# Shared and routed output-bias matmuls of the routing pass: operands held on two partition ranges, one half of the tokens each

A Trainium2 kernel in raw Bass, reviewed for correctness before it was run.

## The reference

~~~python
import numpy as np
import jax
import jax.numpy as jnp
def _softmax(x, axis=-1):
    return jax.nn.softmax(x, axis=axis)
def _gelu(x):
    return jax.nn.gelu(x, approximate=True)
def _silu(x):
    return jax.nn.silu(x)
def _sigmoid(x):
    return jax.nn.sigmoid(x)
def _layernorm(x, axis=-1, eps=1e-05):
    m = jnp.mean(x, axis=axis, keepdims=True)
    v = jnp.var(x, axis=axis, keepdims=True)
    return (x - m) / jnp.sqrt(v + eps)
def _scatter_add(tgt, idx, src, axis=0):
    return tgt.at[idx].add(src)
def _segment_sum(src, seg, n):
    return jax.ops.segment_sum(src, seg, n)
kernel_name = 'mk_xattn_ffn_d1_seqx_r4_01846d'
def setup_inputs(seed: int=0):
    np.random.seed(seed)
    _w = jnp.asarray
    def _rec_inputs():
        import jax
        import jax.numpy as jnp
        _rk = jax.random.key(seed)
        x = -0.0002928 + 1 * jax.random.normal(jax.random.fold_in(_rk, 1), (8, 512, 256), jnp.float32)
        _lenS = 512 - jax.random.randint(jax.random.fold_in(_rk, 7), (8,), 0, max(1, 512 // 4) + 1, jnp.int32)
        _lenS2 = 512 - jax.random.randint(jax.random.fold_in(_rk, 8), (8,), 0, max(1, 512 // 4) + 1, jnp.int32)
        _ctx_1024P = jax.random.normal(jax.random.fold_in(_rk, 11), (8, 16, 256), jnp.float32)
        _ctx_1024c = jax.random.dirichlet(jax.random.fold_in(_rk, 511), 0.3 * jnp.ones((16,), jnp.float32), (8, 512))
        _ctx_1024t = jnp.einsum('bsk,bkd->bsd', _ctx_1024c, _ctx_1024P)
        _ctx_1024t = _ctx_1024t * jax.lax.rsqrt(jnp.mean(jnp.square(_ctx_1024t)) + 1e-12) * 0.953939
        ctx_1024 = -1.39393e-06 + 0.999914 * (_ctx_1024t + 0.3 * jax.random.normal(jax.random.fold_in(_rk, 611), (8, 512, 256), jnp.float32))
        return (x, ctx_1024)
    x, ctx_1024 = _rec_inputs()
    def _L0_xattn_setup():
        import jax, jax.numpy as jnp
        import numpy as np
        B, S, D, NH = (2, 512, 256, 8)
        DH = D // NH
        EPS = 1e-06
        LN_EPS = 1e-05
        def _mlstm_cell(q, k, v, igate_w, igate_b, fgate_w, fgate_b, ln_scale):
            Slen = q.shape[0]
            ifg = jnp.concatenate([q, k, v], axis=-1)
            ig = (ifg @ igate_w.T + igate_b).T
            fg = (ifg @ fgate_w.T + fgate_b).T
            qh = q.reshape(Slen, NH, DH).transpose(1, 0, 2)
            kh = k.reshape(Slen, NH, DH).transpose(1, 0, 2)
            vh = v.reshape(Slen, NH, DH).transpose(1, 0, 2)
            log_f = jax.nn.log_sigmoid(fg)
            cs = jnp.cumsum(log_f, axis=1)
            fg_mat = cs[:, :, None] - cs[:, None, :]
            mask = jnp.tril(jnp.ones((Slen, Slen), dtype=bool))
            log_fg_mat = jnp.where(mask, fg_mat, -jnp.inf)
            log_D = log_fg_mat + ig[:, None, :]
            max_log_D = jnp.max(log_D, axis=-1, keepdims=True)
            D_mat = jnp.exp(log_D - max_log_D)
            qk = jnp.einsum('hsd,htd->hst', qh, kh) / np.sqrt(DH)
            C = qk * D_mat
            normalizer = jnp.maximum(jnp.abs(C.sum(axis=-1, keepdims=True)), jnp.exp(-max_log_D))
            h = jnp.einsum('hst,htd->hsd', C / (normalizer + EPS), vh)
            h = h.transpose(1, 0, 2).reshape(Slen, D)
            mu = h.mean(axis=-1, keepdims=True)
            var = h.var(axis=-1, keepdims=True)
            return (h - mu) / jnp.sqrt(var + LN_EPS) * ln_scale
        key = jax.random.key(seed)
        ks = jax.random.split(key, 8)
        rnd = lambda k, sh, s=1.0: jax.random.normal(k, sh, dtype=jnp.float32) * s
        return {'q': rnd(ks[0], (B, S, D)), 'k': rnd(ks[1], (B, S, D)), 'v': rnd(ks[2], (B, S, D)), 'igate_w': rnd(ks[3], (NH, 3 * D), 0.02), 'igate_b': jnp.linspace(3.0, 6.0, NH, dtype=jnp.float32), 'fgate_w': rnd(ks[4], (NH, 3 * D), 0.02), 'fgate_b': rnd(ks[5], (NH,), 0.3162278), 'ln_scale': jnp.ones((D,), dtype=jnp.float32)}
    _L0_xattn_all = _L0_xattn_setup()
    _L0_xattn_in = {k: v for k, v in _L0_xattn_all.items() if k in ('igate_w', 'igate_b', 'fgate_w', 'fgate_b', 'ln_scale')}
    del _L0_xattn_all
    def _L0_ffn_setup():
        import jax, jax.numpy as jnp
        import numpy as np
        B, T, C = (2, 256, 256)
        H = 1024
        E_R, E_S, K = (8, 2, 2)
        def _rmsnorm(x, g):
            eps = jnp.finfo(x.dtype).eps
            return x * jax.lax.rsqrt(jnp.mean(x * x, axis=-1, keepdims=True) + eps) * g
        def _experts_mlp(x, g, W1, b1, W2, b2):
            xn = _rmsnorm(x, g)
            h = jnp.einsum('btc,ech->bteh', xn, W1) + b1
            h = jax.nn.gelu(h, approximate=False)
            return jnp.einsum('bteh,ehc->btec', h, W2) + b2
        key = jax.random.key(seed)
        ks = jax.random.split(key, 12)
        s = 0.02
        return {'u': jax.random.normal(ks[0], (B, T, C), dtype=jnp.float32), 'g_shared': jnp.ones((C,), jnp.float32), 'W1_s': jax.random.normal(ks[1], (E_S, C, H), jnp.float32) * s, 'b1_s': jax.random.normal(ks[2], (E_S, H), jnp.float32) * s, 'W2_s': jax.random.normal(ks[3], (E_S, H, C), jnp.float32) * s, 'b2_s': jax.random.normal(ks[4], (E_S, C), jnp.float32) * s, 'g_routed': jnp.ones((C,), jnp.float32), 'W1_r': jax.random.normal(ks[5], (E_R, C, H), jnp.float32) * s, 'b1_r': jax.random.normal(ks[6], (E_R, H), jnp.float32) * s, 'W2_r': jax.random.normal(ks[7], (E_R, H, C), jnp.float32) * s, 'b2_r': jax.random.normal(ks[8], (E_R, C), jnp.float32) * s, 'centroids': jax.random.normal(ks[9], (C, E_R), jnp.float32) * s}
    _L0_ffn_all = _L0_ffn_setup()
    _L0_ffn_in = {k: v for k, v in _L0_ffn_all.items() if k in ('g_shared', 'W1_s', 'b1_s', 'W2_s', 'b2_s', 'g_routed', 'W1_r', 'b1_r', 'W2_r', 'b2_r', 'centroids')}
    del _L0_ffn_all
    return {'x': x, 'ctx_1024': ctx_1024, 'L0_xattn_igate_w': _L0_xattn_in['igate_w'], 'L0_xattn_igate_b': _L0_xattn_in['igate_b'], 'L0_xattn_fgate_w': _L0_xattn_in['fgate_w'], 'L0_xattn_fgate_b': _L0_xattn_in['fgate_b'], 'L0_xattn_ln_scale': _L0_xattn_in['ln_scale'], 'L0_ffn_g_shared': _L0_ffn_in['g_shared'], 'L0_ffn_W1_s': _L0_ffn_in['W1_s'], 'L0_ffn_b1_s': _L0_ffn_in['b1_s'], 'L0_ffn_W2_s': _L0_ffn_in['W2_s'], 'L0_ffn_b2_s': _L0_ffn_in['b2_s'], 'L0_ffn_g_routed': _L0_ffn_in['g_routed'], 'L0_ffn_W1_r': _L0_ffn_in['W1_r'], 'L0_ffn_b1_r': _L0_ffn_in['b1_r'], 'L0_ffn_W2_r': _L0_ffn_in['W2_r'], 'L0_ffn_b2_r': _L0_ffn_in['b2_r'], 'L0_ffn_centroids': _L0_ffn_in['centroids']}
def reference(x, ctx_1024, L0_xattn_igate_w, L0_xattn_igate_b, L0_xattn_fgate_w, L0_xattn_fgate_b, L0_xattn_ln_scale, L0_ffn_g_shared, L0_ffn_W1_s, L0_ffn_b1_s, L0_ffn_W2_s, L0_ffn_b2_s, L0_ffn_g_routed, L0_ffn_W1_r, L0_ffn_b1_r, L0_ffn_W2_r, L0_ffn_b2_r, L0_ffn_centroids):
    import jax
    import jax.numpy as jnp
    def _L0_xattn_ref(q, k, v, igate_w, igate_b, fgate_w, fgate_b, ln_scale):
        import jax, jax.numpy as jnp
        import numpy as np
        B, S, D, NH = (2, 512, 256, 8)
        DH = D // NH
        EPS = 1e-06
        LN_EPS = 1e-05
        def _mlstm_cell(q, k, v, igate_w, igate_b, fgate_w, fgate_b, ln_scale):
            Slen = q.shape[0]
            ifg = jnp.concatenate([q, k, v], axis=-1)
            ig = (ifg @ igate_w.T + igate_b).T
            fg = (ifg @ fgate_w.T + fgate_b).T
            qh = q.reshape(Slen, NH, DH).transpose(1, 0, 2)
            kh = k.reshape(Slen, NH, DH).transpose(1, 0, 2)
            vh = v.reshape(Slen, NH, DH).transpose(1, 0, 2)
            log_f = jax.nn.log_sigmoid(fg)
            cs = jnp.cumsum(log_f, axis=1)
            fg_mat = cs[:, :, None] - cs[:, None, :]
            mask = jnp.tril(jnp.ones((Slen, Slen), dtype=bool))
            log_fg_mat = jnp.where(mask, fg_mat, -jnp.inf)
            log_D = log_fg_mat + ig[:, None, :]
            max_log_D = jnp.max(log_D, axis=-1, keepdims=True)
            D_mat = jnp.exp(log_D - max_log_D)
            qk = jnp.einsum('hsd,htd->hst', qh, kh) / np.sqrt(DH)
            C = qk * D_mat
            normalizer = jnp.maximum(jnp.abs(C.sum(axis=-1, keepdims=True)), jnp.exp(-max_log_D))
            h = jnp.einsum('hst,htd->hsd', C / (normalizer + EPS), vh)
            h = h.transpose(1, 0, 2).reshape(Slen, D)
            mu = h.mean(axis=-1, keepdims=True)
            var = h.var(axis=-1, keepdims=True)
            return (h - mu) / jnp.sqrt(var + LN_EPS) * ln_scale
        return jax.vmap(lambda qq, kk, vv: _mlstm_cell(qq, kk, vv, igate_w, igate_b, fgate_w, fgate_b, ln_scale))(q, k, v)
    def _L0_ffn_ref(u, g_shared, W1_s, b1_s, W2_s, b2_s, g_routed, W1_r, b1_r, W2_r, b2_r, centroids):
        import jax, jax.numpy as jnp
        import numpy as np
        B, T, C = (2, 256, 256)
        H = 1024
        E_R, E_S, K = (8, 2, 2)
        def _rmsnorm(x, g):
            eps = jnp.finfo(x.dtype).eps
            return x * jax.lax.rsqrt(jnp.mean(x * x, axis=-1, keepdims=True) + eps) * g
        def _experts_mlp(x, g, W1, b1, W2, b2):
            xn = _rmsnorm(x, g)
            h = jnp.einsum('btc,ech->bteh', xn, W1) + b1
            h = jax.nn.gelu(h, approximate=False)
            return jnp.einsum('bteh,ehc->btec', h, W2) + b2
        h_s = _experts_mlp(u, g_shared, W1_s, b1_s, W2_s, b2_s).sum(axis=-2)
        scores = jax.nn.sigmoid(u @ centroids)
        gpk, i_topk = jax.lax.top_k(scores, K)
        gk = gpk / scores.sum(axis=-1, keepdims=True)
        routed_all = _experts_mlp(u, g_routed, W1_r, b1_r, W2_r, b2_r)
        routed_topk = jnp.take_along_axis(routed_all, i_topk[..., None], axis=2)
        h_r = (gk[..., None] * routed_topk).sum(axis=-2)
        return u + h_s + h_r
    x = x + _L0_xattn_ref(_layernorm(x, axis=-1), ctx_1024, ctx_1024, L0_xattn_igate_w, L0_xattn_igate_b, L0_xattn_fgate_w, L0_xattn_fgate_b, L0_xattn_ln_scale)
    x = x + _L0_ffn_ref(_layernorm(x, axis=-1), L0_ffn_g_shared, L0_ffn_W1_s, L0_ffn_b1_s, L0_ffn_W2_s, L0_ffn_b2_s, L0_ffn_g_routed, L0_ffn_W1_r, L0_ffn_b1_r, L0_ffn_W2_r, L0_ffn_b2_r, L0_ffn_centroids)
    return x
_drawn_inputs = setup_inputs
def setup_inputs(seed=0):
    import zlib
    import numpy as np
    out = dict(_drawn_inputs(seed))
    spreads = {'L0_xattn_ln_scale': (1.0, 0.2),
     'L0_ffn_g_shared': (1.0, 0.6),
     'L0_ffn_g_routed': (1.0, 0.6)}
    factors = {'L0_ffn_b1_s': 8.0,
     'L0_ffn_b2_s': 5.764,
     'L0_ffn_W1_r': 6.353,
     'L0_ffn_b1_r': 8.0,
     'L0_ffn_W2_r': 6.178,
     'L0_ffn_b2_r': 30.548,
     'L0_ffn_centroids': 7.017}
    for name, (base, spread) in spreads.items():
        noise = np.random.default_rng([zlib.crc32(name.encode()), seed]).standard_normal(out[name].shape)
        drawn = base * np.exp(spread * noise) if base else spread * noise
        out[name] = jnp.asarray(drawn.astype(out[name].dtype))
    for name, factor in factors.items():
        out[name] = (out[name] * factor).astype(out[name].dtype)
    return out
~~~

## The kernel before

This version passed the check below.

Parts that the change does not touch are left out, as marked.

~~~python
import concourse.bass as bass
from concourse import mybir
from contextlib import ExitStack
fp32 = mybir.dt.float32
fp32r = mybir.dt.float32r
bf16 = mybir.dt.bfloat16
i32 = mybir.dt.int32
ALU = mybir.AluOpType
ACT = mybir.ActivationFunctionType
AX = mybir.AxisListType
P = 128
LN_EPS = 1e-5
RMS_EPS = 1.1920928955078125e-07
NORM_EPS = 1e-6
MASKED = -1.0e30
def xattn_moe_kernel(nc, x, ctxt, ig_w, ig_b, fg_w, fg_b, ln_scale, g_s, W1_s, b1_s, W2_s, b2_s,
                     g_r, W1_r, b1_r, W2_r, b2_r, centroids, out):
    B, S, D = x.shape
    NH = ig_w.shape[0]
    DH = D // NH
    J = S // P
    KD = D // P
    HG = NH // KD
    NS, _, HID = W1_s.shape
    NE = W1_r.shape[0]
    M = HID // P
    VW = DH + 1
    HW = HG * VW
    PW = 3 * VW
    VPAD = 2
    C = B * J
    T = 256
    TJ = T // P
    TOPK = 2
    NT = (B * S * TOPK + NE * (T - 1)) // T
    NFULL = B * S * TOPK // T
    HALVES = B * S // P
    RH = (B * S + T) // P
    tj = lambda n: TJ if n < NFULL else TJ // 2
    rows_to = lambda n: sum(tj(m) for m in range(n))
    SCALE = float(DH) ** -0.5
    IG, FG, TR = 0, 32, 64
    NR = 3
    HR = NR * NH
    KE = FG + HR
    CAP = B * S
    XW = D + 4
    REGION = CAP + T
    xs_dram = nc.dram_tensor("sorted_tokens", [NE * REGION + T, XW], fp32).ap()
# ... lines 50 to 54 left out
    with whole:
        def sb(stack, name, shape, dt=fp32):
            return stack.enter_context(nc.sbuf_tensor(name, shape, dt))
        def sem(name):
            return whole.enter_context(nc.semaphore(name))
        psum = [whole.enter_context(nc.psum_tensor(f"bank{i}", [P, 512], fp32)) for i in range(8)]
# ... lines 61 to 65 left out
        WN = KD * HID
        big = [sb(whole, "big_0", [P, 2 * WN]), sb(whole, "big_1", [P, 2 * WN])]
        qcT = sb(whole, "qcT", [P, 2 * KD, S])
        raw = big
        xt = [qcT[:, KD * i:KD * i + KD, :].rearrange("p k s -> p (k s)")[:, 0:TJ * XW].rearrange("p (j d) -> p j d", d=XW)
              for i in range(2)]
# ... lines 72 to 94 left out
        A = lambda name, shape, dt=fp32: sb(stage_a, name, shape, dt)
        identb = A("identb", [P, P], bf16)
        causal = A("causal", [P, P], bf16)
        gate_w = A("gate_w", [P, 2 * KD, KE])
        ig_bias = A("ig_bias", [HR, 1])
        fg_bias = A("fg_bias", [KE, 1])
        negsel = A("negsel", [HR, NH])
        pick_row = A("pick_row", [KE, NH], bf16)
        take_one = A("take_one", [KE, 1])
        take_two = A("take_two", [KE, 1])
        A("space", [P, HG])
        blockmask = A("blockmask", [P, HG, VW])
        lnsc = A("lnsc", [P, D])
        gs_col = A("gs_col", [P, KD])
        cent = A("cent", [P, KD, NE])
        whs = A("whs", [P, NS, 2 * WN], fp32r)
        wls = A("wls", [P, NS, 2 * WN], fp32r)
        b1s = A("b1s", [P, NS, M])
        eps = A("eps", [P, 2])
        spare = big[1][0:KE, :].bitcast(bf16)
        exp_rhs = spare[:, 0:J * NH * P].rearrange("p (j h s) -> p j h s", j=J, h=NH)
        head16 = spare[:, J * NH * P:J * NH * P + S]
        tail16 = spare[:, J * NH * P + S:J * NH * P + 2 * S]
        low16 = spare[:, J * NH * P + 2 * S:J * NH * P + 3 * S]
        rest = big[1][0:KE, 3 * WN // 2:3 * WN // 2 + 2 * S].rearrange("p (n s) -> p n s", s=S)
        b2aug = big[1][0:NE + NS, 2816:2816 + D]
        ends_rhs = A("ends_rhs", [NH, J - 1, NH])
        exp_lhs = A("exp_lhs", [KE, S], bf16)
        ones8 = A("ones8", [TJ * NE, P])
        rows = A("rows", [72, S])
        frow = A("frow", [KE, 3, S])
        cs = frow[0:HR, 0, :]
        gT = frow[0:NE + NS, 1, :]
        zcol = A("zcol", [P, 1])
        vaug = A("vaug", [P, J, NH + VPAD, VW])
        xb = A("xb", [P, J, D])
        cb = A("cb", [P, J, D])
        qn = A("qn", [P, J, D])
        norm_x, norm_u = ((A(f"bn6_{n}", [P, J, 6]), A(f"mv_{n}", [P, J, 2]), A(f"nw_{n}", [P, 5, J])) for n in "xu")
        roots = A("roots", [P, 5, 2, J])
        cols = A("cols", [P, 3 * P])
        earg = A("earg", [P, P])
        eexp = A("eexp", [P, P])
        NPAIR = J * (J - 1) // 2
        state = A("state", [P, KD, J - 1, HW])
        chunk = A("chunk", [P, 2 * NH * P])
        wv = chunk[:, 0:NPAIR * NH * VW].rearrange("p (n h e) -> p n h e", n=NPAIR, h=NH)
        decay = chunk[:, 0:NH * P].rearrange("p (h s) -> p h s", h=NH)
        ct = chunk[:, NH * P:2 * NH * P].rearrange("p (h s) -> p h s", h=NH)
        hn = A("hn", [P, J, NH, VW])
        rnorm = A("rnorm", [P, 3, J * NH])
# ... lines 146 to 154 left out
        NHB = 3
        LAG = 2
        hraw = A("shared_hraw", [P, NHB, S])
        hhi = A("shared_hhi", [P, NHB, S], fp32r)
        hlo = A("shared_hlo", [P, NHB, S], fp32r)
        gw_nat = qcT[0:KE, 0:2, :].rearrange("p a s -> p (a s)")[:, 0:3 * D]
        JE = J * NE
        logits = A("logits", [P, J, NE])
# ... lines 163 to 190 left out
        GATE_LOADS, LOADS = 4, 2 + NS
        PIECES = 2 * WN * NS // S
# ... lines 193 to 197 left out
        PE_W = PIECES // NS
# ... lines 199 to 210 left out
            return W2_s[e, m * P:(m + S // D) * P, :].rearrange("(m p) d -> p m d", p=P)
        with nc.Block() as block:
            @block.sync
            def _(sp):
                sp.dma_start(xb[:, :, :], x_v[0]).then_inc(s_x, 16)
                sp.dma_start(cb[:, :, :], c_v[0]).then_inc(s_c, 16)
            @block.gpsimd
            def _(pool):
                nc.gpsimd.memset(ident[:, :], 0.0)
                nc.gpsimd.memset(negsel[:, :], 0.0)
                nc.gpsimd.memset(causal[:, :], 0.0)
                nc.gpsimd.memset(exp_lhs[:, :], 0.0)
                nc.gpsimd.memset(ones8[:, :], 1.0)
                nc.gpsimd.memset(pick_row[:, :], 0.0)
                nc.gpsimd.memset(rows[:, :], 0.0)
                nc.gpsimd.memset(blockmask[:, :, :], SCALE)
                nc.gpsimd.memset(vaug[:, :, :, :], 1.0)
                nc.gpsimd.memset(zcol[:, :], 0.0)
                nc.gpsimd.memset(gT, 1.0)
                nc.gpsimd.memset(ones[:, :], 1.0)
                nc.gpsimd.memset(tri[:, :], 1.0)
                nc.gpsimd.memset(prior[:, :, :], 1.0)
                nc.gpsimd.memset(absent[:, :], 3.0 * CAP)
                nc.gpsimd.iota(limits[:, :], pattern=[[P, HALVES]], base=0, channel_multiplier=0,
                               allow_small_or_imprecise_dtypes=True)
                nc.gpsimd.iota(pair_no[:, 0:NFULL], pattern=[[1, NFULL]], base=0, channel_multiplier=0,
                               allow_small_or_imprecise_dtypes=True)
                nc.gpsimd.iota(pair_no[:, NFULL:NFULL + 8], pattern=[[1, 4], [0, 2]], base=NFULL, channel_multiplier=0,
                               allow_small_or_imprecise_dtypes=True)
                nc.gpsimd.iota(numbers[:, :], pattern=[[1, NT]], base=0, channel_multiplier=0,
                               allow_small_or_imprecise_dtypes=True)
                nc.gpsimd.iota(expert_no[:, :], pattern=[[1, NE]], base=0, channel_multiplier=0,
                               allow_small_or_imprecise_dtypes=True)
                nc.gpsimd.iota(count[:, :], pattern=[[REGION, NE]], base=0, channel_multiplier=0,
                               allow_small_or_imprecise_dtypes=True)
                nc.gpsimd.iota(first_row[:, :], pattern=[[REGION, NE]], base=0, channel_multiplier=0,
                               allow_small_or_imprecise_dtypes=True)
                nc.gpsimd.iota(token[:, :], pattern=[[P, J]], base=1, channel_multiplier=1,
                               allow_small_or_imprecise_dtypes=True)
                nc.gpsimd.memset(eps[:, 0:1], LN_EPS)
                nc.gpsimd.memset(eps[:, 1:2], RMS_EPS).then_inc(s_const, 1)
# ... lines 252 to 263 left out
                                        base=0, pattern=[[1, NE], [-1, NE]], channel_multiplier=0)
                nc.gpsimd.affine_select(out=blockmask[:, :, :], in_=blockmask[:, :, :], compare_op=ALU.is_ge,
                                        fill=0.0, base=0, pattern=[[-DH, HG], [0, VW]], channel_multiplier=1)
                nc.gpsimd.memset(exp_lhs[0:HR, :], 1.0).then_inc(s_const, 1)
                pool.wait_ge(s_const, 2)
                for r in range(1, NR):
                    nc.gpsimd.affine_select(out=negsel[:, :], in_=negsel[:, :], compare_op=ALU.not_equal, fill=-1.0,
                                            base=-r * NH, pattern=[[-1, NH]], channel_multiplier=1)
                    nc.gpsimd.affine_select(out=pick_row[:, :], in_=pick_row[:, :], compare_op=ALU.not_equal, fill=1.0,
                                            base=-FG - r * NH, pattern=[[-1, NH]], channel_multiplier=1
                                            ).then_inc(s_const, 1)
                    pool.wait_ge(s_const, 2 + r)
                nc.gpsimd.affine_select(out=blockmask[:, :, :], in_=blockmask[:, :, :], compare_op=ALU.is_ge,
                                        fill=0.0, base=DH - 1, pattern=[[DH, HG], [0, VW]], channel_multiplier=-1)
                nc.gpsimd.tensor_copy(identb[:, :], ident[:, :])
            @block.vector
            def _(dve):
                nc.vector.memset(gw_nat, 0.0).then_inc(s_cpre, 1)
                nc.vector.memset(take_one[:, :], -1.0)
                nc.vector.memset(take_two[:, :], -1.0).then_inc(s_take, 1)
                dve.wait_ge(s_take, 1)
                for at in (IG, FG):
                    nc.vector.memset(take_one[at:at + NH, :], 0.0)
                    nc.vector.memset(take_two[at:at + 2 * NH, :], 0.0)
            @block.scalar
            def _(sc):
                sc.wait_ge(s_cpre, 1)
                with nc.allow_non_contiguous_dma(reason="small transposed vectors"):
                    for at, w in ((IG, ig_w), (FG, fg_w)):
                        sc.dma_start(gw_nat[at:at + HR, :], w.unsqueeze(0).to_broadcast([NR, NH, 3 * D])).then_inc(s_gate, 16)
                    for dst, v in ((ig_bias[0:HR, :], ig_b), (fg_bias[FG:KE, :], fg_b)):
                        sc.dma_start(dst, v.rearrange("(r h o) -> r h o", r=1, o=1).to_broadcast([NR, NH, 1])).then_inc(s_gate, 16)
        s_zero, ends_known, tables_known = sem("s_zero"), sem("ends_at_ready"), sem("tables_known")
        s_fill, s_scat, s_base_out = sem("s_fill"), sem("s_scat"), sem("s_base_out")
        s_b2 = sem("s_b2")
        minus_exp, chain_r, picked, counted, counts_read = (
            sem(n) for n in ("minus_exp", "chain_r", "picked", "counted", "counts_read"))
        slots_ready, gT_done, gT_ready = (sem(n) for n in ("slots_ready", "gT_done", "gT_ready"))
        absent_ready, absent_turned, absent_least, absent_spread, chain_z = (
            sem(n) for n in ("absent_ready", "absent_turned", "absent_least", "absent_spread", "chain_z"))
# ... lines 304 to 318 left out
        OWN_FRONT, OWN_BACK, OWN_ROUTE = 24, 38, 23
        EH = NH // 2 + 1
        U = NS * M
        NW = (J - 1) * (J - 1) * NH
        START = "f f f f w w w f f w w f f S w w w 0 w w 0 w w 1 w w g 1 w 2 w g 2 3 3 g T T T V V g g V W h g u g u X g".split()
        FIRST = "S 0 U 0 1 A U 1 F U Q 2 U F 2 B U P 3 U 3 D G M T E U T U T R V U V U V U R U W U X C U c".split()
        ORDER = "S 0 L H Y 0 U 1 A U 1 F U Q 2 U F 2 B U P 3 U 3 D U G M T E U T U Z T U Z R V U V U V U R U W U X C U c".split()
        ORDER_6 = "S 0 L H Y 0 U 1 A U 1 U Q 2 U 2 B U P 3 U 3 D U T E U T T U V U V V U W U X U U U U".split()
        assert ORDER.count("U") == U and ORDER_6.count("U") == U and FIRST.count("U") + START.count("u") == U and START.count("w") == PIECES
        att_bank, up_bank, down_bank = psum[0:4], psum[4:6], psum[6:8]
        def banks(b, j):
            return psum[4:8] if b == 0 and j % 2 else att_bank
        def passes(engine, parts):
            backs, fronts, routes = {}, {}, {}
# ... lines 333 to 379 left out
            def end(self):
                assert self.k == self.n, self.k
        with nc.Block() as block:
            @block.sync
            def _(sp):
                def load(dst, src, b, signal):
                    sp.dma_start(dst[:, :, :], src[b]).then_inc(signal, 16)
                with nc.allow_non_contiguous_dma(reason="small transposed vectors"):
                    sp.dma_start(gs_col[:, :], g_s.rearrange("(k p) -> p k", p=P)).then_inc(s_gs, 16)
                for n in range(PE_W):
                    sp.dma_start(slots_w[n], w_piece(n)).then_inc(s_wload, 16)
                for n in range(PE_W, PIECES - 1):
                    sp.dma_start(slots_w[n], w_piece(n)).then_inc(s_wload_1, 16)
                with nc.allow_non_contiguous_dma(reason="small transposed vectors"):
                    sp.dma_start(lnsc[:, :], ln_scale.rearrange("(o d) -> o d", o=1).to_broadcast([P, D])).then_inc(s_load, 16)
                    sp.dma_start(cent[:, :, :], centroids.rearrange("(k p) e -> p k e", p=P)).then_inc(s_load, 16)
                    for e in range(NS):
                        sp.dma_start(b1s[:, e, :], b1_s[e, :].rearrange("(m p) -> p m", p=P)).then_inc(s_load, 16)
                sp.dma_start(b2aug[0:NE, :], b2_r[:, :]).then_inc(s_b2, 16)
                sp.dma_start(b2aug[NE:NE + NS, :], b2_s[:, :]).then_inc(s_b2, 16)
                sp.wait_ge(q_ready, 1)
                load(xb, x_v, 1, s_x)
                sp.wait_ge(s_wls, 1)
                sp.dma_start(slots_w[PIECES - 1], w_piece(PIECES - 1)).then_inc(s_wlast, 16)
                sp.wait_ge(state_done, 1)
                load(cb, c_v, 1, s_c)
                sp.wait_ge(s_wls, PIECES - 1)
                load(xr, x_v, 0, s_xr)
                for b in range(1, B):
                    if b > 1:
                        sp.wait_ge(q_ready, b)
                        load(xb, x_v, b, s_x)
                        sp.wait_ge(state_done, b)
                        load(cb, c_v, b, s_c)
                    sp.wait_ge(x1_ready, b)
                    load(xr, x_v, b, s_xr)
                sp.wait_ge(s_zero, 1)
                sp.dma_start(xs_dram[NE * REGION:NE * REGION + T, :].rearrange("(p j) d -> p j d", j=TJ), zeros).then_inc(s_fill, 16)
# ... lines 418 to 427 left out
            def _(pool):
# ... lines 429 to 455 left out
                for j in range(J):
                    last = nc.gpsimd.tensor_copy(exp_rhs[FG:KE, j, :, :],
                                                 pick_row[FG:KE, :].unsqueeze(2).to_broadcast([HR, NH, P]))
                last.then_inc(s_const, 1)
                pool.wait_ge(s_const, 6)
# ... lines 461 to 473 left out
            def _(sc):
                def front(b):
# ... lines 476 to 478 left out
                    for j in range(J):
                        sc.wait_ge(tr_done, J * b + j + 1)
                        nc.scalar.copy(qcT[:, :, j * P:(j + 1) * P],
                                       att_bank[j][:, :].rearrange("p (k s) -> p k s", s=P)).then_inc(qcT_ready, 1)
                    yield
                    yield
                    sc.wait_ge(gates_done, b + 1)
                    if b == 0:
                        sc.wait_ge(s_gate, 16 * GATE_LOADS)
                    f = frow[FG:KE]
                    own.done(nc.scalar.activation(f[:, 0, :], att_bank[3][FG:KE, :], ACT.Abs,
                                                  bias=fg_bias[FG:KE, :]))
                    own.done(nc.scalar.activation(f[:, 1, :], f[:, 0, :], ACT.Exp, scale=-1.0))
                    nc.scalar.activation(f[:, 0, :], f[:, 1, :], ACT.Ln, bias=1.0).then_inc(logsig_ready, 1)
# ... lines 493 to 495 left out
                    sc.wait_ge(rows_ready, b + 1)
                    nc.scalar.copy(head16, rows[0:KE, :]).then_inc(head_ready, 1)
                    sc.wait_ge(earg_ready, b + 1)
                    nc.scalar.activation(eexp[:, :], earg[:, :], ACT.Exp).then_inc(eexp_ready, 1)
                    yield
                    sc.wait_ge(rest_ready, b + 1)
                    nc.scalar.copy(exp_lhs[FG:KE, :], rest[FG:KE, 1, :])
                    sc.wait_ge(low_ready, b + 1)
                    if b == 0:
# ... lines 505 to 510 left out
                def back(b):
# ... lines 512 to 528 left out
                    for k in range(KD):
                        last = nc.scalar.copy(unT[:, k, :], att_bank[k][:, :])
                    last.then_inc(unT_ready, 1)
                    yield
                    yield
                def unit(b, k):
                    sc.wait_ge(up_done, U * b + k + 1)
                    if b == 0 and k == 0:
                        sc.wait_ge(s_load, 16 * LOADS)
                    if k >= NHB:
                        sc.wait_ge(unit_done, U * b + k - NHB + 1)
                    nc.scalar.activation(hraw[:, k % NHB, :], up_bank[k % 2][:, :], ACT.Gelu,
                                         bias=b1s[:, k // M, k % M:k % M + 1]).then_inc(gelu_done, 1)
                    sc.wait_ge(gelu_done, U * b + k + 1)
                    nc.scalar.copy(hhi[:, k % NHB, :], hraw[:, k % NHB, :]).then_inc(hhi_ready, 1)
                def finish(b):
                    sc.wait_ge(fin_ready, b + 1)
                    sc.dma_start(out_v[b], base[:, :, :]).then_inc(s_base_out, 16)
                def route(b):
                    sc.wait_ge(logit_read, b + 1)
                    nc.scalar.activation(prob[:, :, :], logits[:, :, :], ACT.Exp, scale=-1.0).then_inc(minus_exp, 1)
                    yield
                    yield
                    yield
                    sc.wait_ge(gT_done, b + 1)
                    nc.scalar.copy(gT[0:NE, :], att_bank[1][0:NE, :]).then_inc(gT_ready, 1)
                    yield
                    yield
                    yield
                    yield
                def split(n):
                    if n == 0:
                        sc.wait_ge(s_gs, 16)
                        sc.wait_ge(s_wload, 16 * PE_W)
                    if n == PE_W:
                        sc.wait_ge(s_wload_1, 16 * (PIECES - 1 - PE_W))
                    if n == PIECES - 1:
                        sc.wait_ge(s_wlast, 16)
                    if n % PE_W < KD * HID // S:
                        k = n % PE_W // (HID // S)
                        nc.scalar.activation(piece(whs, n), slots_w[n], ACT.Copy, scale=gs_col[:, k:k + 1]).then_inc(s_whs, 1)
                    else:
                        nc.scalar.copy(piece(whs, n), slots_w[n]).then_inc(s_whs, 1)
                def hand_over(b):
                    sc.wait_ge(unT_ready, b + 1)
                    nc.scalar.copy(xhs[:, :, :], unT[:, :, :]).then_inc(xhs_ready, 1)
                passes(sc, {"front": front, "back": back, "unit": unit, "hand_over": hand_over, "split": split, "idle": lambda: None,
                            "base": lambda b: None, "finish": finish, "late": lambda b: None, "route": route})
            @block.vector
            def _(dve):
# ... lines 579 to 600 left out
                def gate_weights():
                    dve.wait_ge(s_gwT, 1)
                    pv = psum[4][:, 0:3 * KD * KE].rearrange("p (n g) -> p n g", g=KE)
                    nc.vector.tensor_copy(gate_w[:, :, :], pv[:, 0:2 * KD, :]).then_inc(s_cpre, 1)
                    dve.wait_ge(s_cpre, 2)
# ... lines 606 to 615 left out
                def front(b):
# ... lines 617 to 629 left out
                    dve.wait_ge(own_act, 2 * b + 1)
                    f = frow[FG:KE]
                    own.done(ts(f[:, 2, :], att_bank[3][FG:KE, :], fg_bias[FG:KE, :], 0.0, ALU.add, ALU.min))
                    yield
                    dve.wait_ge(logsig_ready, b + 1)
                    own.done(tt(f[:, 2, :], f[:, 2, :], f[:, 0, :], ALU.subtract))
                    own.done(nc.vector.tensor_tensor_scan(cs[:, :], zcol[FG:KE, :].to_broadcast([HR, S]),
                                                          f[:, 2, :], 0.0, ALU.add, ALU.add))
                    own.done(stt(rows[FG:KE, :], att_bank[3][IG:IG + HR, :], ig_bias[:, :], cs[:, :],
                                 ALU.add, ALU.subtract))
                    own.done(nc.vector.tensor_tensor_scan(rows[0:HR, :], rows[FG:KE, :], rows[FG:KE, :],
                                                          -3.0e38, ALU.max, ALU.max))
                    tt(rows[TR:TR + NH, :], cs[0:NH, :], rows[0:NH, :], ALU.add).then_inc(rows_ready, 1)
# ... lines 643 to 647 left out
                    own.done(nc.vector.tensor_copy(cols[:, 0:J * 72 + (J - 1) * NH],
                                                   att_bank[3][:, 0:J * 72 + (J - 1) * NH]))
                    cv = cols[:, 0:J * 72].rearrange("p (j r) -> p j r", r=72)
                    nm = cols[:, J * 72:J * 72 + (J - 1) * NH].rearrange("p (j h) -> p j h", h=NH)
# ... lines 652 to 659 left out
                    dve.wait_ge(head_ready, b + 1)
                    own.done(stt(rest[:, 0, :], head16, take_one[:, :], rows[0:KE, :], ALU.mult, ALU.add))
                    own.done(nc.vector.tensor_copy(tail16, rest[:, 0, :]))
                    own.done(stt(rest[:, 1, :], tail16, take_two[:, :], rest[:, 0, :], ALU.mult, ALU.add))
# ... lines 664 to 675 left out
                def back(b):
# ... lines 677 to 680 left out
                    for g in range(KD):
                        last = tt(state[:, g, :, :], att_bank[2 + g][:, 0:(J - 1) * HW].rearrange("p (j c) -> p j c", c=HW),
                                  bm, ALU.mult)
                    last.then_inc(state_ready, 1)
# ... lines 685 to 913 left out
            def _(pe):
                mm, tr = nc.tensor.matmul, nc.tensor.transpose
                def front(b):
# ... lines 917 to 922 left out
                    if b > 1:
                        pe.wait_ge(hn_ready, J * b)
                        pe.wait_ge(gT_ready, b - 1)
                    for j in range(J):
                        for k in range(KD):
# ... lines 928 to 945 left out
                    mm(att_bank[3][:, J * 72:J * 72 + (J - 1) * NH], ones8[0:NH, :],
                       ends_rhs[:, :, :].rearrange("p j h -> p (j h)"), start=True, stop=True).then_inc(cols_done, 1)
                    yield
                    yield
                def back(b):
                    if b > 0:
                        pe.wait_ge(logit_read, b)
                    for j in range(J - 1):
                        pe.wait_ge(wv_ready, (J - 1) * b + j + 1)
                        for g in range(KD):
                            for i in range(j + 1):
                                last = mm(att_bank[2 + g][:, j * HW:(j + 1) * HW], cb[:, i, g * P:(g + 1) * P],
                                          wv[:, j * (j + 1) // 2 + i, g * HG:(g + 1) * HG, :].rearrange("p h e -> p (h e)"),
                                          start=i == 0, stop=i == j)
                    last.then_inc(state_done, 1)
                    yield
                    def exponents(j):
                        cj = slice(j * P, (j + 1) * P)
                        for g in range(KD):
                            mm(banks(b, j)[g][:, :], identb[:, :], causal[:, :].unsqueeze(1).to_broadcast([P, HG, P]),
                               start=True, stop=False)
                        for g in range(KD):
                            last = mm(banks(b, j)[g][:, :], exp_lhs[:, cj],
                                      exp_rhs[:, j, g * HG:(g + 1) * HG, :].rearrange("p h s -> p (h s)"),
                                      start=False, stop=True)
                        last.then_inc(exp_done, 1)
                    def score_half(j, half):
                        cj = slice(j * P, (j + 1) * P)
                        for g in range(KD):
                            for odd in range(2):
                                r = 2 * half + odd
                                at = (2 * g + half) * P
                                last = mm(banks(b, j)[2 + odd][:, at:at + P], qcT[r * DH:(r + 1) * DH, KD + g, cj],
                                          qcT[r * DH:(r + 1) * DH, g, cj], start=True, stop=True)
                        last.then_inc(score_done, 1)
                    def scores(j):
# ... lines 982 to 1001 left out
                    for j in range(J):
# ... lines 1003 to 1009 left out
                        if j > 0:
                            for g in range(KD):
                                mm(banks(b, j)[0][:, g * HW:(g + 1) * HW], qcT[:, g, cj], state[:, g, j - 1, :],
                                   start=True, stop=True)
                        pe.wait_ge(ct_ready, J * b + j + 1)
                        vflat = vaug[:, j, :, :].rearrange("p h e -> p (h e)")
                        for h in range(NH):
                            last = mm(banks(b, j)[2 + h // HG][:, (h % HG) * PW:(h % HG + 1) * PW], ct[:, h, :],
                                      vflat[:, h * VW:h * VW + PW], start=True, stop=True)
                        last.then_inc(pv_done, 1)
                        yield
# ... lines 1021 to 1023 left out
                    for k in range(KD):
                        for j in range(J):
                            last = tr(att_bank[k][:, j * P:(j + 1) * P], un[:, j, k * P:(k + 1) * P], ident[:, :])
                    last.then_inc(unT_done, 1)
                    yield
# ... lines 1029 to 1031 left out
                    for j in range(J):
                        for k in range(KD):
                            last = mm(att_bank[2][:, j * NE:(j + 1) * NE], unT[:, k, j * P:(j + 1) * P], cent[:, k, :],
                                      start=k == 0, stop=k == KD - 1)
                    last.then_inc(logit_done, 1)
                    yield
                def second(b, k):
# ... lines 1039 to 1043 left out
                    for j in range(J):
                        for t, (h, w) in enumerate(((hhi, whs), (hhi, wls), (hlo, whs))):
                            last = mm(down_bank[j // 2][:, (j % 2) * D:(j % 2 + 1) * D],
                                      h[:, k % NHB, j * P:(j + 1) * P], w[:, e, wsl],
                                      start=k == 0 and t == 0 and j % 2 == 0, stop=k == U - 1 and t == 2,
                                      skip_group_check=True)
                    last.then_inc(unit_done, 1)
                def unit(b, k):
# ... lines 1052 to 1058 left out
                    for c in range(KD):
                        wsl = slice(c * HID + m * P, c * HID + (m + 1) * P)
                        for t, (w, x_) in enumerate(((whs, xhs), (whs, xls), (wls, xhs))):
                            last = mm(up_bank[k % 2][:, :], w[:, e, wsl], x_[:, c, :],
                                      start=c == 0 and t == 0, stop=c == KD - 1 and t == 2)
                    last.then_inc(up_done, 1)
# ... lines 1065 to 1070 left out
                def route(b):
                    yield
                    yield
                    pe.wait_ge(picked, b + 1)
                    cb1 = att_bank[1]
                    mm(cb1[:, 0:JE], tri[:, :], sel[:, :], start=True, stop=False, skip_group_check=True)
                    for j in range(1, J):
                        mm(cb1[:, j * NE:JE], ones[:, :], sel[:, 0:JE - j * NE], start=False, stop=j == J - 1,
                           skip_group_check=True)
                    for j in range(J):
                        last = mm(cb1[:, JE:JE + NE], ones[:, :], sel[:, j * NE:(j + 1) * NE], start=False,
                                  stop=j == J - 1, skip_group_check=True)
                    last.then_inc(counted, 1)
                    yield
                    pe.wait_ge(counts_read, b + 1)
                    for j in range(J):
                        last = tr(cb1[0:NE, j * P:(j + 1) * P], gate8[:, j * NE:(j + 1) * NE], ident[:, :])
                    last.then_inc(gT_done, 1)
                    yield
                    pe.wait_ge(gT_ready, b + 1)
                    pe.wait_ge(s_b2, 32)
                    for j in range(J):
                        mm(down_bank[j // 2][:, (j % 2) * D:(j % 2 + 1) * D], gT[:, j * P:(j + 1) * P], b2aug,
                           start=False, stop=False, skip_group_check=True)
                    if b == B - 1:
                        yield
                        pe.wait_ge(absent_ready, 1)
                        tr(cb1[0:TJ * NE, 0:P], spot[:, 0:TJ * NE], ident[:, :]).then_inc(absent_turned, 1)
                        yield
                        pe.wait_ge(absent_least, 1)
                        mm(cb1[:, P:P + TJ * NE], ones8[:, :], spot[0:TJ * NE, 48:48 + TJ * NE], start=True, stop=True
                           ).then_inc(absent_spread, 1)
                    yield
                pe.wait_ge(s_gate, 16 * GATE_LOADS)
                for n in range(3 * KD):
                    last = tr(psum[4][:, n * KE:(n + 1) * KE], gw_nat[:, n * P:(n + 1) * P], ident[0:KE, 0:KE])
                last.then_inc(s_gwT, 1)
                def idle():
                    mm(psum[5][:, :], ident[:, :], ident[:, :].unsqueeze(1).to_broadcast([P, HG, P]), start=True, stop=True)
                passes(pe, {"split": lambda n: None, "idle": idle, "front": front, "back": back, "unit": unit, "hand_over": lambda b: None,
                            "base": lambda b: None, "finish": lambda b: None, "late": late, "route": route})
        stage_a.close()
        stage_c = ExitStack()
        NHB = 8
        LAG = 4
        Cc = lambda name, shape, dt=fp32: sb(stage_c, name, shape, dt)
        PIECE = 2 * WN // M
# ... lines 1118 to 1121 left out
        NG = 4
# ... lines 1123 to 1139 left out
        YB = TJ * D // 512
        NU = 4 // YB
        y_bank = [psum[NU + i * YB:NU + (i + 1) * YB] for i in range(2)]
        x_bank = psum[6:8]
        XSTEP = 3
        FIRST_PIECES = tuple(k * NP1 // KD + h for h in range(NP1 // KD) for k in range(KD))
# ... lines 1146 to 1151 left out
        with nc.Block() as block:
# ... lines 1153 to 1165 left out
            def _(pe):
# ... lines 1167 to 1175 left out
                def second(n, i, m):
# ... lines 1177 to 1184 left out
                    for j in range(tj(n)):
                        for t, (l, w) in enumerate(((hhi, whi), (hhi, wlo), (hlo, whi))):
                            last = nc.tensor.matmul(
                                y_bank[i][j * D // 512][:, (j * D) % 512:(j * D) % 512 + D], l[:, h, j * P:(j + 1) * P],
                                w[i][:, wsl], start=m == 0 and t == 0 and (j * D) % 512 == 0,
                                stop=m == M - 1 and t == 2, skip_group_check=True)
                    last.then_inc(t_step, 1)
                def body(n, i, r):
# ... lines 1193 to 1197 left out
                    for m in range(M):
# ... lines 1199 to 1203 left out
                        for k in range(KD):
                            wsl = slice(k * HID + m * P, k * HID + (m + 1) * P)
                            for t, (w, x_) in enumerate(((whi, xhi), (whi, xlo), (wlo, xhi))):
                                last = nc.tensor.matmul(ub[:, 0:T], w[i][:, wsl], x_[i][:, k, :],
                                                        start=k == 0 and t == 0, stop=k == KD - 1 and t == 2)
# ... lines 1209 to 1221 left out
            def _(sc):
                def weights(n, i, r, m):
# ... lines 1224 to 1231 left out
                    psl = slice(m * PIECE, (m + 1) * PIECE)
                    nc.scalar.copy(whi[i][:, psl], raw[i][:, psl]).then_inc(t_whi, 1)
                def output(n, i, r):
                    sc.wait_ge(t_step, M * n + M)
# ... lines 1236 to 1242 left out
                def body(n, i, r):
# ... lines 1244 to 1247 left out
                    for m in range(M):
# ... lines 1249 to 1253 left out
                        if m % 2:
                            h = m % NHB
                            sc.wait_ge(t_gelu, M * n + m + 1)
                            nc.scalar.copy(hhi[:, h - 1:h + 1, 0:tj(n) * P], hraw[:, h - 1:h + 1, 0:tj(n) * P]).then_inc(t_hhi, 1)
                        if m == LAG and n > 0:
                            output(n - 1, 1 - i, r - 1 + i)
# ... lines 1260 to 1358 left out
_INS = ['x', 'ctx_1024', 'L0_xattn_igate_w', 'L0_xattn_igate_b', 'L0_xattn_fgate_w', 'L0_xattn_fgate_b',
        'L0_xattn_ln_scale', 'L0_ffn_g_shared', 'L0_ffn_W1_s', 'L0_ffn_b1_s', 'L0_ffn_W2_s', 'L0_ffn_b2_s',
        'L0_ffn_g_routed', 'L0_ffn_W1_r', 'L0_ffn_b1_r', 'L0_ffn_W2_r', 'L0_ffn_b2_r', 'L0_ffn_centroids']
def kernel(**inputs):
# ... lines 1363 to 1368 left out
    for name in _INS:
        a = _np.ascontiguousarray(inputs[name])
        arrays[f"in_{name}_dram"] = a
        args.append(nc.dram_tensor(f"in_{name}_dram", a.shape, _mybir.dt.from_np(a.dtype), kind="ExternalInput").ap())
    o = nc.dram_tensor("out_0_dram", inputs['x'].shape, _mybir.dt.float32, kind="ExternalOutput").ap()
# ... lines 1374 to 1377 left out
~~~

## The change

The K=10 matmuls that add the gated routed biases and the shared biases to the second FFN accumulators used only the first row group of the PE array, one after another. The change keeps a second copy of the bias rows at partition 64 and puts the second half of the transposed gates there as well. The four matmuls then alternate between two row groups and two PSUM banks and can overlap. The arithmetic per token is meant to stay the same.

~~~diff
--- before.py
+++ after.py
@@ -116,16 +116,17 @@
         head16 = spare[:, J * NH * P:J * NH * P + S]
         tail16 = spare[:, J * NH * P + S:J * NH * P + 2 * S]
         low16 = spare[:, J * NH * P + 2 * S:J * NH * P + 3 * S]
         rest = big[1][0:KE, 3 * WN // 2:3 * WN // 2 + 2 * S].rearrange("p (n s) -> p n s", s=S)
-        b2aug = big[1][0:NE + NS, 2816:2816 + D]
+        UP = 64
+        b2aug = [big[1][a:a + NE + NS, 2816:2816 + D] for a in (0, UP)]
         ends_rhs = A("ends_rhs", [NH, J - 1, NH])
         exp_lhs = A("exp_lhs", [KE, S], bf16)
         ones8 = A("ones8", [TJ * NE, P])
         rows = A("rows", [72, S])
-        frow = A("frow", [KE, 3, S])
+        frow = A("frow", [P, 3, S])
         cs = frow[0:HR, 0, :]
-        gT = frow[0:NE + NS, 1, :]
+        gT = [frow[a:a + NE + NS, 1, h * S // 2:(h + 1) * S // 2] for h, a in enumerate((0, UP))]
         zcol = A("zcol", [P, 1])
         vaug = A("vaug", [P, J, NH + VPAD, VW])
         xb = A("xb", [P, J, D])
         cb = A("cb", [P, J, D])
@@ -225,9 +226,9 @@
                 nc.gpsimd.memset(rows[:, :], 0.0)
                 nc.gpsimd.memset(blockmask[:, :, :], SCALE)
                 nc.gpsimd.memset(vaug[:, :, :, :], 1.0)
                 nc.gpsimd.memset(zcol[:, :], 0.0)
-                nc.gpsimd.memset(gT, 1.0)
+                nc.gpsimd.memset(gT[0], 1.0)
                 nc.gpsimd.memset(ones[:, :], 1.0)
                 nc.gpsimd.memset(tri[:, :], 1.0)
                 nc.gpsimd.memset(prior[:, :, :], 1.0)
                 nc.gpsimd.memset(absent[:, :], 3.0 * CAP)
@@ -278,8 +279,9 @@
                 nc.gpsimd.tensor_copy(identb[:, :], ident[:, :])
             @block.vector
             def _(dve):
                 nc.vector.memset(gw_nat, 0.0).then_inc(s_cpre, 1)
+                nc.vector.memset(gT[1], 1.0)
                 nc.vector.memset(take_one[:, :], -1.0)
                 nc.vector.memset(take_two[:, :], -1.0).then_inc(s_take, 1)
                 dve.wait_ge(s_take, 1)
                 for at in (IG, FG):
@@ -394,10 +396,11 @@
                     sp.dma_start(lnsc[:, :], ln_scale.rearrange("(o d) -> o d", o=1).to_broadcast([P, D])).then_inc(s_load, 16)
                     sp.dma_start(cent[:, :, :], centroids.rearrange("(k p) e -> p k e", p=P)).then_inc(s_load, 16)
                     for e in range(NS):
                         sp.dma_start(b1s[:, e, :], b1_s[e, :].rearrange("(m p) -> p m", p=P)).then_inc(s_load, 16)
-                sp.dma_start(b2aug[0:NE, :], b2_r[:, :]).then_inc(s_b2, 16)
-                sp.dma_start(b2aug[NE:NE + NS, :], b2_s[:, :]).then_inc(s_b2, 16)
+                for copy in b2aug:
+                    sp.dma_start(copy[0:NE, :], b2_r[:, :]).then_inc(s_b2, 16)
+                    sp.dma_start(copy[NE:NE + NS, :], b2_s[:, :]).then_inc(s_b2, 16)
                 sp.wait_ge(q_ready, 1)
                 load(xb, x_v, 1, s_x)
                 sp.wait_ge(s_wls, 1)
                 sp.dma_start(slots_w[PIECES - 1], w_piece(PIECES - 1)).then_inc(s_wlast, 16)
@@ -550,9 +553,10 @@
                     yield
                     yield
                     yield
                     sc.wait_ge(gT_done, b + 1)
-                    nc.scalar.copy(gT[0:NE, :], att_bank[1][0:NE, :]).then_inc(gT_ready, 1)
+                    nc.scalar.copy(gT[0][0:NE, :], att_bank[1][0:NE, 0:S // 2])
+                    nc.scalar.copy(gT[1][0:NE, :], att_bank[1][0:NE, S // 2:S]).then_inc(gT_ready, 1)
                     yield
                     yield
                     yield
                     yield
@@ -1087,12 +1091,13 @@
                         last = tr(cb1[0:NE, j * P:(j + 1) * P], gate8[:, j * NE:(j + 1) * NE], ident[:, :])
                     last.then_inc(gT_done, 1)
                     yield
                     pe.wait_ge(gT_ready, b + 1)
-                    pe.wait_ge(s_b2, 32)
-                    for j in range(J):
-                        mm(down_bank[j // 2][:, (j % 2) * D:(j % 2 + 1) * D], gT[:, j * P:(j + 1) * P], b2aug,
-                           start=False, stop=False, skip_group_check=True)
+                    pe.wait_ge(s_b2, 64)
+                    for j in range(J // 2):
+                        for h in range(2):
+                            mm(down_bank[h][:, j * D:(j + 1) * D], gT[h][:, j * P:(j + 1) * P], b2aug[h],
+                               start=False, stop=False, skip_group_check=True)
                     if b == B - 1:
                         yield
                         pe.wait_ge(absent_ready, 1)
                         tr(cb1[0:TJ * NE, 0:P], spot[:, 0:TJ * NE], ident[:, :]).then_inc(absent_turned, 1)
~~~

## The check

The check is the build for the chip, then a run in the instruction-level simulator with its race detector on. The run must end, and the outputs must be finite and agree with the reference within bounds. The ways it can end:

A. it passes
B. a data race: two accesses to the same memory (SBUF, PSUM or DRAM) that nothing orders, a PSUM bank conflict among them
C. a semaphore race: a wait that different increments can meet, or an increment or clear that is not ordered with a wait and can change what the wait sees
D. deadlock or hang: instructions wait on each other for ever, whether the build finds the cycle, the simulator stops, or the run times out
E. NaN or inf turns up in an output or on the way
F. wrong values: finite, but they differ from the reference by more than the check allows
G. a read of memory that was never written or still holds another tile's data, or an access out of bounds
H. the build refuses the kernel: no space, an operand or instruction that the hardware rules do not allow, or a check of the builder such as low-precision accumulation
I. the chip stops the program with an error

## The review, before the run

**Index map.** With S=512, P=128 and J=4, `gT[0]` holds columns 0:256 at partitions 0:10, and `gT[1]` holds columns 256:512 at partitions 64:74. The old matmul paired token block `j` with `down_bank[j // 2]` at column `(j % 2) * D`. The new one uses block 2h+j, bank h and column `j * D`. The four (block, bank, column) triples are the same set, and both halves of the ACT copy take the matching columns of `att_bank[1]`.

**PSUM banks and row tiles.** The PSUM page of the Trainium skill says that different row tiles must not write one bank and quadrant at the same time. Here row tile 0 writes only `down_bank[0]` and row tile 64 writes only `down_bank[1]`, so the alternating order is safe. The neighbouring writers of these banks, `second`, use K=128. They occupy every row group and cannot overlap either tile. The K=16 `ones8` matmul writes bank 1. `score_half` already uses fp32 row tiles at 32-partition steps, with one bank per parity, so this form is proven in the passing version.

**Accumulation flags.** All four stay `start=False`, at the same place in the PE order, so no has_written bits are cleared. The group is opened by `second` as before.

**`frow`.** It grows from 56 to 128 partitions. A narrower tensor already reserved its bytes on all partitions, so space and addresses do not move. `f = frow[FG:KE]` is partitions 32:56 and `cs` is row 0 of partitions 0:24. Neither meets partitions 64:74.

**Uninitialised reads.** Rows 8 and 9 of each half must stay 1.0 for the shared biases. Pool sets `gT[0]` over its 256 columns, and DVE sets `gT[1]` with `nc.vector.memset(gT[1], 1.0)`. The ACT copies write only `[0:NE]`.

**DVE memset against ACT and PE.** The memset precedes `memset(take_two...).then_inc(s_take, 1)`, on which DVE waits. PE later waits for `picked` and `counts_read`, which come from the routing chain, and ACT waits for `gT_done`. The block boundary also lies between them.

**`gT_ready`.** It still rises once per batch, now on the second ACT copy. Completion in order covers the first copy, both for PE's read of `gT` and for reuse of bank 1. Over B=8 batches, the waits `b + 1` and `b - 1` keep their meaning.

**Overwriting `gT` in the next batch.** ACT waits for `gT_done` at b+1. PE raises it after the bias matmuls of the batch before, in program order.

**`s_b2`.** Two copies of two DMAs at 16 each give 64. The wait is `pe.wait_ge(s_b2, 64)`, the full total, so partial completions cannot satisfy it. The DMAs sit before any new wait, so no cycle appears.

**`b2aug[1]` in `big[1]`.** Columns 2816:3072 lie between `low16`, which ends at fp32 column 2816, and `rest`, which starts at 3072. Those views cover only partitions 0:56. The new copy takes partitions 64:74. A full-height weight slot over these columns would already have hit the old `b2aug`. Only a view placed on the upper partitions alone could collide. This place deserves the least trust, because the `slots_w` definitions and some views are not shown.

**Operand rules.** Both matmul operands start at partition 64 with K=10 and 128 output partitions. The ACT copy reads PSUM at partition 0 and writes SBUF at partition 64. Both are quadrant starts, and DVE already shifts partitions in `stt(rows[FG:KE, :], att_bank[3][IG:IG + HR, :], ...)`. No DVE instruction gains two inputs in different quadrants.

**Stale names.** `gT` and `b2aug` are now lists. Every visible use is indexed or loops over the list (`for copy in b2aug`), and a use in the omitted lines would fail at build.

**Numerics.** Same operands, dtypes and products. Only the order between two independent banks changes.

Chances: A 92%, B 2%, C 0.5%, D 0.5%, E 0.5%, F 1.5%, G 1%, H 1.5%, I 0.5%.

Forecast: A

## The result

The version passed the check.

## An earlier try

An earlier version of this change failed with a data race:

~~~text
RaceCondition: Serialization hazard (Pool instruction with Q7 core 4 writing SBUF partitions 64-79 then Pool instruction with Q7 core 0 writing SBUF partitions 64-79): the earlier instruction is Pool instruction #14 and engine Pool is only synchronized with Pool instructions through #4 when the current instruction issues; two Q7 cores both reading, or both writing, the same 16 SBUF partitions at the same time can corrupt data and hang the Pool engine (seen on trn2 hardware). Make the Pool engine wait for the earlier instruction's completion before it issues the current one.
Earlier instruction:
I-65 :  PL Memset out=[dt.float32@zcol_set:[[1, 128], [1, 1]]] mode=Const constant=0 
Current instruction:
I-67 :  PL Memset out=[dt.float32@frow_set+99072:[[1536, 10], [1, 256]]] mode=Const constant=1065353216 
~~~

From that version to this one:

~~~diff
--- before.py
+++ after.py
@@ -221,20 +221,19 @@
                 nc.gpsimd.memset(negsel[:, :], 0.0)
                 nc.gpsimd.memset(causal[:, :], 0.0)
                 nc.gpsimd.memset(exp_lhs[:, :], 0.0)
                 nc.gpsimd.memset(ones8[:, :], 1.0)
                 nc.gpsimd.memset(pick_row[:, :], 0.0)
                 nc.gpsimd.memset(rows[:, :], 0.0)
                 nc.gpsimd.memset(blockmask[:, :, :], SCALE)
                 nc.gpsimd.memset(vaug[:, :, :, :], 1.0)
                 nc.gpsimd.memset(zcol[:, :], 0.0)
-                for half in gT:
-                    nc.gpsimd.memset(half, 1.0)
+                nc.gpsimd.memset(gT[0], 1.0)
                 nc.gpsimd.memset(ones[:, :], 1.0)
                 nc.gpsimd.memset(tri[:, :], 1.0)
                 nc.gpsimd.memset(prior[:, :, :], 1.0)
                 nc.gpsimd.memset(absent[:, :], 3.0 * CAP)
                 nc.gpsimd.iota(limits[:, :], pattern=[[P, HALVES]], base=0, channel_multiplier=0,
                                allow_small_or_imprecise_dtypes=True)
                 nc.gpsimd.iota(pair_no[:, 0:NFULL], pattern=[[1, NFULL]], base=0, channel_multiplier=0,
                                allow_small_or_imprecise_dtypes=True)
                 nc.gpsimd.iota(pair_no[:, NFULL:NFULL + 8], pattern=[[1, 4], [0, 2]], base=NFULL, channel_multiplier=0,
@@ -275,18 +274,19 @@
                                             base=-FG - r * NH, pattern=[[-1, NH]], channel_multiplier=1
                                             ).then_inc(s_const, 1)
                     pool.wait_ge(s_const, 2 + r)
                 nc.gpsimd.affine_select(out=blockmask[:, :, :], in_=blockmask[:, :, :], compare_op=ALU.is_ge,
                                         fill=0.0, base=DH - 1, pattern=[[DH, HG], [0, VW]], channel_multiplier=-1)
                 nc.gpsimd.tensor_copy(identb[:, :], ident[:, :])
             @block.vector
             def _(dve):
                 nc.vector.memset(gw_nat, 0.0).then_inc(s_cpre, 1)
+                nc.vector.memset(gT[1], 1.0)
                 nc.vector.memset(take_one[:, :], -1.0)
                 nc.vector.memset(take_two[:, :], -1.0).then_inc(s_take, 1)
                 dve.wait_ge(s_take, 1)
                 for at in (IG, FG):
                     nc.vector.memset(take_one[at:at + NH, :], 0.0)
                     nc.vector.memset(take_two[at:at + 2 * NH, :], 0.0)
             @block.scalar
             def _(sc):
                 sc.wait_ge(s_cpre, 1)
~~~

## Why

**The initial ones.** Rows 8 and 9 of each half must stay 1.0, because the shared biases in `b2aug` rows `NE:NE + NS` are multiplied by them. The ACT copies write only `[0:NE]`. The lower half is set by Pool with `nc.gpsimd.memset(gT[0], 1.0)` and the upper half by DVE with `nc.vector.memset(gT[1], 1.0)`.

**Which engine sets the upper half is what separates the two runs.** The earlier try ran both memsets on Pool and failed with a data race. The current instruction in the message is at `frow_set+99072`. With 3 * 512 = 1536 elements per row, 99072 = 64 * 1536 + 512 + 256, which is partition 64, plane 1, column 256: `gT[1]`.

The earlier instruction is the memset of `zcol`, over 128 partitions. No byte is shared. The clash is over the cores: in the `zcol` memset, core 4 writes partitions 64-79. In a memset that starts at partition 64, core 0 writes them. Pool had waited only through its instruction #4, so nothing kept the two cores apart.

The Trainium skill's GPSIMD page says consecutive Pool instructions are no barrier between the cores. The message has core 0 writing partitions 64-79 in the memset that starts there, which indicates that the cores are dealt out from an instruction's start partition. It also says that two cores writing the same 16 partitions at the same time can corrupt data and hang the Pool engine. `gT[0]` starts at partition 0, so core 0 serves partitions 0-15 there, as in the memsets around it.

**What orders the DVE memset.** It stands before `nc.vector.memset(take_two[:, :], -1.0).then_inc(s_take, 1)`, and DVE waits for that increment. The next accesses shown come much later: ACT, which overwrites eight of the ten rows, waits for `gT_done` and PE for `gT_ready` in the routing pass. The race detector accepted the order; some of the signals between them are in lines left out.

**The gates.** Only the second ACT copy raises `gT_ready`. The first is earlier on the same engine, and the run found no race on either half. In the next batch, ACT's copies wait for a `gT_done` that PE raises after the previous batch's bias matmuls in its own program.

**The bias copies.** Four DMAs raise `s_b2` by 16 each, and the wait was raised to `pe.wait_ge(s_b2, 64)`. Left at 32, the wait could have passed while a copy was still landing (not run).

**The space in `big[1]`.** Columns 2816:3072 at partitions 64:74 lie beside `exp_rhs`, `head16`, `tail16`, `low16` and `rest`, all cut from `big[1][0:KE, ...]`, partitions 0:56. A use of the upper partitions in lines left out cannot be checked here, but the run found neither a race nor wrong values.

**Banks and row groups.** `gT[h]` and `b2aug[h]` start at partition 0 or 64, and `down_bank[h]` goes with the same h. Each row group therefore writes its own bank. Token block 2h+j goes to bank h at column `j * D`, as before, and within a bank the order is unchanged. Keeping h as the row group but letting both groups write one bank could have broken the rule on row tiles, since nothing separates the four matmuls (not run).

**Not settled.** One passing run does not show whether the matmuls overlap or how much time that saves.

## On a chip

The run does not measure time on a chip, and the actual overlap of the two row groups stays open. That the two row groups must not write one bank at once rests on the skill's PSUM page, and the code keeps them on separate banks; the hazard between Pool cores rests on the tool message, which says it was seen on trn2 hardware.

## The review in hindsight

The forecast was right. The steps that carried it hold up: the index map showed the same (block, bank, column) triples, the count of 64 matched four DMAs, and "row tile 0 writes only `down_bank[0]` and row tile 64 writes only `down_bank[1]`" closed the bank conflict.

One question was left unasked, though it does not touch the passing version. Under "Uninitialised reads" the review records "Pool sets `gT[0]` over its 256 columns, and DVE sets `gT[1]`" and there treats it as a question of coverage, which is right for this version. It does not ask whether a Pool instruction in that unsynchronised run of memsets may start at a partition other than 0. That was the point on which the earlier try failed, and no step written in the review tests for it. The visible sign was a start partition of 64 soon after memsets over all 128 partitions, with no Pool wait shown between.

The review also names the block boundary, which the code shows, but no printed line shows that it acts as a barrier. The `s_take` wait is printed, while part of the semaphore chain after it is in lines left out.

## What to carry to other kernels

When a buffer moves to a higher start partition, look again at every Pool instruction that reads or writes it. By the tool message the Q7 cores are counted from the instruction's start partition, so it can clash with a Pool instruction that shares no bytes but reaches the same group of 16 partitions through another core. Check each Pool instruction before and after it that no wait separates from it. If it moves to another engine, as done here, check its order against the buffer's other users again. When more DMAs raise one semaphore, recount every wait on it against the new full total.
